# A change to a kernel

A Trainium2 kernel in raw Bass. Each change is traced through the code before it is run; then its result is given, and at the end why.

## The inputs

From the reference program:

~~~python
kernel_name = 'mk_seq_postln_d2_jaxref_r8_347a53'
~~~

The reference program's inputs, by name, type and shape:

~~~text
L0_attn_x: float32 [16, 256, 128]
L0_attn_ln1_g: float32 [128]
L0_attn_ln1_b: float32 [128]
L0_attn_w_qkv: float32 [128, 384]
L0_attn_b_qkv: float32 [384]
L0_attn_w_out: float32 [128, 128]
L0_attn_b_out: float32 [128]
L0_attn_ln2_g: float32 [128]
L0_attn_ln2_b: float32 [128]
L0_attn_w1: float32 [128, 512]
L0_attn_b1: float32 [512]
L0_attn_w2: float32 [512, 128]
L0_attn_b2: float32 [128]
L0_ffn_gate_weight: float32 [8, 128]
L0_ffn_w1: float32 [8, 512, 128]
L0_ffn_b1: float32 [8, 512]
L0_ffn_w2: float32 [8, 128, 512]
L0_ffn_b2: float32 [8, 128]
L1_attn_Wq: float32 [128, 128]
L1_attn_Wk: float32 [128, 128]
L1_attn_Wv: float32 [128, 128]
L1_attn_Wo: float32 [128, 128]
L1_attn_bo: float32 [128]
L1_ffn_gate_w: float32 [128, 8]
L1_ffn_w1: float32 [8, 128, 512]
L1_ffn_b1: float32 [8, 512]
L1_ffn_w2: float32 [8, 512, 128]
L1_ffn_b2: float32 [8, 128]
~~~

## The kernel

This version passes the check below. Parts that the changes do not touch are left out, as marked.

~~~python
import concourse.bass as bass
from concourse import mybir
from contextlib import ExitStack
P = 128
NB, TB, C = 16, 256, 128
T = NB * TB
NT = T // P
H, HD = 16, 8
BK = 64
E, F = 8, 512
FB = F // P
CT = 512
NC_ = T // CT
EPS = 1e-5
NEG = -1e30
KEEP_FROM = 4 * 128 * 6
ALU = mybir.AluOpType
ACT = mybir.ActivationFunctionType
AX = mybir.AxisListType
F32 = mybir.dt.float32
F32R = mybir.dt.float32r
F16 = mybir.dt.float16
# ... lines 23 to 26 left out
    def __init__(self, eng, sem, per, b):
        self.eng, self.sem, self.per, self.b, self.n = eng, sem, per, b, 0
    def inc(self, ins):
        ins.then_inc(self.sem, 1)
        self.n += 1
    def wait(self):
        self.eng.wait_ge(self.sem, self.b * self.per + self.n)
    def link(self, ins):
        self.inc(ins)
        self.wait()
class Turn:
    def __init__(self, i, off):
        self.n, self.p, self.half = i * 2 + off, off % 2, i + off // 2
        self.first = isinstance(i, int) and i * 2 + off < 1
        self.early = isinstance(i, int) and i * 2 + off < 2
def wait(eng, sem, value):
    if isinstance(value, int) and value <= 0:
        return
    eng.wait_ge(sem, value)
def settle(eng, passed):
    eng.sem_inc(passed, 1)
class Mem:
    def __init__(self, nc, ctx, tag):
        self.nc, self.ctx, self.tag, self.sems = nc, ctx, tag, []
        ctx.callback(self.clear)
    def clear(self):
        if self.sems:
            self.nc.clear_and_free_semaphores(self.sems)
            self.nc.all_engine_barrier()
    def sb(self, name, shape, dt=F32):
        return self.ctx.enter_context(self.nc.sbuf_tensor(f"{self.tag}__{name}", shape, dt))
    def ps(self, name, shape, dt=F32):
        return self.ctx.enter_context(self.nc.psum_tensor(f"{self.tag}__{name}", shape, dt))
    def sem(self, name):
        self.sems.append(self.nc.alloc_semaphore(f"{self.tag}__{name}"))
        return self.sems[-1]
PACKS = {
# ... lines 64 to 71 left out
def numbers(shape):
    n = 1
    for v in shape:
        n *= v
    return n
# ... lines 77 to 79 left out
    at, views = 0, {}
# ... lines 81 to 89 left out
class Split:
    def __init__(self, m, keep, w1, w2):
        n = w1.shape[1]
        size = min(n, 2048)
        self.stage = m.sb("stage", [P, 2, size])
        self.landed = [m.sem("landed0"), m.sem("landed1")]
        self.high_done, self.low_done = m.sem("split_high"), m.sem("split_low")
        self.parts = []
        for src, high, low in ((w1, keep["w1h"], keep["w1l"]), (w2, keep["w2h"], keep["w2l"])):
            for c in range(n // size):
                s = slice(c * size, (c + 1) * size)
                self.parts.append((src[:, s], high[:, s], low[:, s]))
    def load(self, sp):
        for c, (src, _, _) in enumerate(self.parts):
            wait(sp, self.low_done, c - 1)
            sp.dma_start(self.stage[:, c % 2], src).then_inc(self.landed[c % 2], 16)
    def high(self, act):
        for c, (_, high, _) in enumerate(self.parts):
            act.wait_ge(self.landed[c % 2], 16 * (c // 2 + 1))
            act.activation(high, self.stage[:, c % 2], ACT.Copy).then_inc(self.high_done, 1)
    def low(self, eng):
        for c, (_, high, low) in enumerate(self.parts):
            eng.wait_ge(self.high_done, c + 1)
            eng.tensor_tensor(low, self.stage[:, c % 2], high.bitcast(F32),
                              ALU.subtract).then_inc(self.low_done, 1)
def skewed(eng, n, step):
    step(Turn(0, 0), None, None)
    step(Turn(0, 1), Turn(0, 0), None)
    with eng.Fori(0, n // 2 - 1) as i:
        for off in (1, 2):
            step(Turn(i, off + 1), Turn(i, off), Turn(i, off - 1))
    last = n // 2 - 1
    step(None, Turn(last, 1), Turn(last, 0))
    step(None, None, Turn(last, 1))
def straight(n, step):
    turns = [Turn(0, s) for s in range(n)] + [None, None]
    for s in range(n + 2):
        step(turns[s], turns[s - 1] if s > 0 else None, turns[s - 2] if s > 1 else None)
# ... lines 128 to 137 left out
def parts_0(step):
    for s in range(NB + STAGES_0 - 1):
        for part in PARTS_0:
            for what, stage, k in part:
                if what == "lift":
                    if s > 0:
                        step(what, s - 1, k)
                elif 0 <= s - stage < NB:
                    step(what, s - stage, k)
def attention_0(nc, d, keep, w1, w2):
    with ExitStack() as ctx:
# ... lines 149 to 176 left out
        S = m.ps("S", [P, 2, 512])
        ST = m.ps("ST", [P, 2, 512])
        OT = m.ps("OT", [P, 512])
        MI = m.ps("MI", [P, 512])
        WA = m.ps("WA", [P, 512])
        WB = m.ps("WB", [P, 512])
        MT = MI[:, 0:256].bitcast(F16).rearrange("p (a b) -> p a b", a=4)
# ... lines 184 to 213 left out
        LOADS = 10
        split = Split(m, keep, w1, w2)
        def rows_landed(eng, n):
            eng.wait_ge(x_first if n < 2 else x_rest, 16)
# ... lines 218 to 220 left out
        @block.sync
        def _(sp):
            sp.dma_start(x[:, 0:4, :], d["x"][:, 0:4, :]).then_inc(x_first, 16)
            for dst, src in ((a32[:], d["a32"]), (ident[:], d["ident"]), (a16[:], d["a16"]), (abf[:], d["abf"]),
                             (bo[:], d["b_out"].to_broadcast([P, C])), (bv[:], d["b_v"]),
                             (ks[0][:, :, 0:BK], d["kpad"]), (ks[1][:, :, 0:BK], d["kpad"]),
                             (ks[2][:, :, 0:BK], d["kpad"]),
                             (keep["gate0"][:], d["gate0"])):
                sp.dma_start(dst, src).then_inc(loaded, 16)
            sp.dma_start(x[:, 4:NT, :], d["x"][:, 4:NT, :]).then_inc(x_rest, 16)
            split.load(sp)
        @block.gpsimd
        def _(pool):
            pool.memset(half[:], -0.5)
            for v in va:
                pool.memset(v[:], 0.0)
            pool.memset(hT[:, 0:BK], 0.0)
            pool.memset(mpad[:], 0.0).then_inc(cleared, 1)
            pool.wait_ge(cleared, 1)
            for v in va:
                pool.memset(v[:, :, :, HD:HD + 1], 1.0).then_inc(cleared, 1)
            pool.wait_ge(cleared, 4)
            pool.wait_ge(loaded, 16 * LOADS)
            def step(what, n, k):
                if what == "stats":
                    pool.wait_ge(var_done, n + 1)
                    settle(pool, passed_pool)
                    t = Tally(pool, pool_ln, 1, n)
                    t.link(pool.tensor_scalar(rstd[:], mv[:, :, 1], EPS, 1.0, ALU.add, ALU.mult))
                    pool.tensor_tensor(rstd[:], rstd[:], half[:], ALU.pow).then_inc(rstd_done, 1)
                if what == "norm":
                    rows_landed(pool, n)
                    for a in range(2):
                        ins = pool.tensor_tensor(keep["xs"][:, 2 * n + a, :], x[:, 2 * n + a, :], bo[:], ALU.add)
                    ins.then_inc(xb_done, 1)
                if what == "weights":
                    for u in (2 * k, 2 * k + 1):
                        pool.wait_ge(exp_done, n * 8 + u + 1)
                        settle(pool, passed_pool)
                        v = pt[:, u % 4, :].rearrange("p (a i) -> p a i", a=8)
                        pool.affine_select(out=v, in_=v, compare_op=ALU.is_ge, fill=0.0, base=BK,
                                           pattern=[[0, 8], [1, BK]],
                                           channel_multiplier=-1).then_inc(causal_done, 1)
            parts_0(step)
            split.low(pool)
        @block.scalar
        def _(act):
            act.wait_ge(loaded, 16 * LOADS)
            act.wait_ge(cleared, 4)
            def step(what, n, k):
                if what == "lift":
                    act.wait_ge(lift_full, n + 1)
                    if n < NB:
                        ins = act.activation(hT[:, BK:BK + TB], WA[:, 0:TB], ACT.Identity, scale=g1, bias=s1)
                    if n >= 4:
                        ins = act.activation(aT[:], WA[:, TB:2 * TB], ACT.Copy)
                    ins.then_inc(lift_free, 1)
                if what == "qk":
                    act.wait_ge(qk_full, n + 1)
                    for a in range(2):
                        ins = act.activation(high[:, a, :], WA[:, a * TB:(a + 1) * TB], ACT.Identity,
                                             bias=cols[:, 2 + a:3 + a])
                    ins.then_inc(high_done, 1)
                if what == "proj":
                    act.wait_ge(proj_full, n * 4 + k + 1)
                    rows2 = (WA, WB)[k % 2][:].rearrange("p (a i) -> p a i", a=2)
                    if k < 2:
                        wait(act, mt_free, n * 2 - 2)
                        ins = act.activation(qs[n % 2][:, 2 * k:2 * k + 2, :], rows2, ACT.Copy)
                    else:
                        wait(act, st_full, n * 8 - 16)
                        ins = act.activation(ks[n % 3][:, 2 * k - 4:2 * k - 2, BK:BK + TB], rows2,
                                             ACT.Identity, bias=cols[:, 5:6])
                    ins.then_inc(proj_free, 1)
                if what == "weights":
                    for u in (2 * k, 2 * k + 1):
                        act.wait_ge(st_full, n * 8 + u + 1)
                        wait(act, pv_done, n * 8 + u - 3)
                        act.activation(pt[:, u % 4, :], ST[:, u % 2, :], ACT.Exp, scale=scale).then_inc(exp_done, 1)
                if what == "copy":
                    act.wait_ge(pv_done, n * 8 + 4 * k + 4)
                    wait(act, back_full, n * 2 - 1 + k)
                    act.activation(ots[:, k, :], OT[:], ACT.Copy).then_inc(ot_free, 1)
            parts_0(step)
            split.high(act)
# ... lines 306 to 382 left out
            def mi_taken(shifts, backs):
                wait(pe, mt_free, shifts)
                wait(pe, back_free, backs)
# ... lines 386 to 482 left out
ORDER_M = [("post0", ()), ("stats", ()), ("norm", ()), ("hidden", (0, 1)), ("hidden", (2, 3)),
           ("post1", ()), ("down", (0, 1)), ("pre", ()), ("low1", ()), ("down", (2, 3)), ("post2", ()),
           ("low0", ())]
def experts(nc, tag, keep, d, n_exp, gelu, norm_first=False, transposed=False, gates=None, out=None):
    with ExitStack() as ctx:
        m = Mem(nc, ctx, tag)
        E_ = n_exp
# ... lines 490 to 495 left out
        acc = m.sb("acc", [P, 2, CT])
        half = m.sb("half", [P, 8])
        st = m.sb("st", [P, 4, 6])
        mv = m.sb("mv", [P, 4, 2])
        rstd = m.sb("rstd", [P, 4])
        r = m.sb("r", [P, 4, C])
        xn = m.sb("xn", [P, 4, C]) if norm_first else r
        if transposed:
            xT = m.sb("xT", [P, CT])
        if norm_first:
            st0 = m.sb("st0", [P, 4, 6])
            mv0 = m.sb("mv0", [P, 4, 2])
            rstd0 = m.sb("rstd0", [P, 4])
            hn = m.sb("hn", [P, 4, C])
            h2 = m.sb("h2", [P, CT])
        else:
            tmp = m.sb("tmp", [P, CT])
            G = [m.sb(f"G{p}", [P, E_, CT]) for p in range(2)]
            g8 = [m.sb(f"g8{p}", [E_, CT]) for p in range(2)]
        HB = m.ps("HB", [P, 4, CT])
        YB = m.ps("YB", [P, 2, CT])
        PB = m.ps("PB", [P, CT])
        QB = m.ps("QB", [P, CT])
        loaded, half_set = m.sem("loaded"), m.sem("half_set")
        g_in = [m.sem(f"g_in{p}") for p in range(2)]
        ln0 = m.sem("ln0")
        var0_done, rstd0_done, pool0 = m.sem("var0_done"), m.sem("rstd0_done"), m.sem("pool0")
        hn_done = m.sem("hn_done")
        qb_full, qb_free = m.sem("qb_full"), m.sem("qb_free")
        xh_done, xl_done = m.sem("xh_done"), m.sem("xl_done")
        h_full, h_free = m.sem("h_full"), m.sem("h_free")
        hi_done, lo_done = m.sem("hi_done"), m.sem("lo_done")
        y_full, y_free = m.sem("y_full"), m.sem("y_free")
        comb = m.sem("comb")
        acc_done = m.sem("acc_done")
        pb_full, pb_free = m.sem("pb_full"), m.sem("pb_free")
        ln1 = m.sem("ln1")
        var_done, rstd_done, pool1 = m.sem("var_done"), m.sem("rstd_done"), m.sem("pool1")
        passed_pool, passed_dve = m.sem("passed_pool"), m.sem("passed_dve")
        xn_done, xa_done = m.sem("xn_done"), m.sem("xa_done")
        xTh_done, xTl_done = m.sem("xTh_done"), m.sem("xTl_done")
        stored = m.sem("stored")
        jobs = 3 if transposed else 1
        loads = [(b1[:], d["b1"]), (cols[:], d["cols"]), (b2[:], d["b2"])]
        ago = min(2, E_)
        def par(turn, e):
            return e % ago
        all_f = tuple(range(FB))
        order = [(what, 0, f) for what, f in ORDER_M]
        if E_ > 1:
            order = [("pre", 0, all_f)]
            for e in range(E_):
                order += [("hidden", e + 1, all_f), ("down", e, all_f)]
                if e == 0:
                    order += [("post0", 0, all_f), ("norm", 0, all_f)]
        def chunk(t, turn):
            return t[:, ds(turn.n * CT, CT)]
        def parts_of(step):
            def go(pre, main, post):
                for what, k, fs in order:
                    ahead = what in ("stats", "pre", "low0") or (what == "hidden" and k == E_)
                    t = pre if ahead else main if what in ("hidden", "down") else post
                    if t:
                        step(what, t, k % E_, fs)
            return go
        block = ctx.enter_context(nc.Block())
        @block.sync
        def _(sp):
            for dst, src in loads:
                sp.dma_start(dst, src).then_inc(loaded, 16)
            def step(what, t, k, fs):
                if what == "pre" and gates is not None:
                    if not t.early:
                        sp.wait_ge(acc_done, t.n - 1)
                    src = gates[:, ds(t.n * CT, CT)]
                    sp.dma_start(g8[t.p][:], src).then_inc(g_in[t.p], 16)
                    sp.dma_start(G[t.p][:], src[None, :, :].to_broadcast([P, E_, CT])).then_inc(g_in[t.p], 16)
                if what == "norm" and out is not None:
                    sp.wait_ge(xn_done, t.n + 1)
                    sp.dma_start(out[:, ds(t.n * 4, 4), :], xn[:]).then_inc(stored, 16)
            skewed(sp, NC_, parts_of(step))
            if out is not None:
                sp.wait_ge(stored, 16 * NC_)
        @block.gpsimd
        def _(pool):
            pool.memset(half[:], -0.5).then_inc(half_set, 1)
            pool.wait_ge(half_set, 1)
            def step(what, t, k, fs):
                if what == "stats":
                    pool.wait_ge(var0_done, t.n + 1)
                    settle(pool, passed_pool)
                    c = Tally(pool, pool0, 1, t.n)
                    c.link(pool.tensor_scalar(rstd0[:], mv0[:, :, 1], EPS, 1.0, ALU.add, ALU.mult))
                    pool.tensor_tensor(rstd0[:], rstd0[:], half[:, 0:4], ALU.pow).then_inc(rstd0_done, 1)
                if what == "low0":
                    pool.wait_ge(xh_done, t.n + 1)
                    pool.tensor_tensor(chunk(keep["xl"], t), h2[:], chunk(keep["xh"], t).bitcast(F32),
                                       ALU.subtract).then_inc(xl_done, 1)
                if what == "low1":
                    pool.wait_ge(xTh_done, t.n + 1)
                    pool.tensor_tensor(chunk(keep["xl"], t), xT[:], chunk(keep["xh"], t).bitcast(F32),
                                       ALU.subtract).then_inc(xTl_done, 1)
                if what == "post0":
                    pool.wait_ge(var_done, t.n + 1)
                    settle(pool, passed_pool)
                    c = Tally(pool, pool1, 1, t.n)
                    c.link(pool.tensor_scalar(rstd[:], mv[:, :, 1], EPS, 1.0, ALU.add, ALU.mult))
                    pool.tensor_tensor(rstd[:], rstd[:], half[:, 0:4], ALU.pow).then_inc(rstd_done, 1)
                if what == "norm" and out is None:
                    pool.wait_ge(xn_done, t.n + 1)
                    settle(pool, passed_pool)
                    pool.tensor_copy(keep["xa"][:, ds(t.n * 4, 4), :], xn[:]).then_inc(xa_done, 1)
            skewed(pool, NC_, parts_of(step))
        @block.scalar
        def _(act):
            act.wait_ge(loaded, 16 * len(loads))
            def step(what, t, k, fs):
                if what == "pre" and norm_first:
                    act.wait_ge(qb_full, t.n + 1)
                    if not t.first:
                        act.wait_ge(xl_done, t.n)
                    act.activation(h2[:], QB[:], ACT.Identity, scale=cols[:, 0:1],
                                   bias=cols[:, 1:2]).then_inc(qb_free, 1)
                    act.wait_ge(qb_free, t.n + 1)
                    act.activation(chunk(keep["xh"], t), h2[:], ACT.Copy).then_inc(xh_done, 1)
                if what == "hidden":
                    j, q = t.n * E_ + k, par(t, k)
                    new = isinstance(j, int) and j < ago
                    for f in fs:
                        act.wait_ge(h_full, j * 4 + f + 1)
                        if f == 0 and not new:
                            act.wait_ge(lo_done, (j - ago) * 2 + 2)
                        act.activation(hf[:, q, f], HB[:, f], gelu,
                                       bias=b1[:, k * FB + f:k * FB + f + 1]).then_inc(h_free, 1)
                        if f % 2:
                            act.wait_ge(h_free, j * 4 + f + 1)
                            if f == 1 and not new:
                                act.wait_ge(y_full, j - ago + 1)
                            act.activation(hh[:, q, f - 1:f + 1], hf[:, q, f - 1:f + 1],
                                           ACT.Copy).then_inc(hi_done, 1)
                if what == "down" and norm_first and fs[-1] == FB - 1:
                    act.wait_ge(y_full, t.n + 1)
                    act.activation(acc[:, t.p], YB[:, 0], ACT.Identity, bias=cols[:, 2:3]).then_inc(y_free, 1)
                if what == "post1":
                    act.wait_ge(pb_full, t.n * jobs + 2)
                    if not t.first:
                        act.wait_ge(xTl_done, t.n)
                        act.wait_ge(pb_full, t.n * jobs)
                    act.activation(xT[:], PB[:], ACT.Copy).then_inc(pb_free, 1)
                    act.wait_ge(pb_free, t.n * jobs + 2)
                    act.activation(chunk(keep["xh"], t), xT[:], ACT.Copy).then_inc(xTh_done, 1)
            skewed(act, NC_, parts_of(step))
        @block.vector
        def _(dve):
            def step(what, t, k, fs):
                x1 = lambda a: keep["x1"][:, ds(t.n * 4 + a, 1), :].rearrange("p a c -> p (a c)")
                if what == "stats":
                    c = Tally(dve, ln0, 11, t.n)
                    for a in range(4):
                        c.inc(dve.bn_stats(st0[:, a, :], x1(a)))
                    c.wait()
                    settle(dve, passed_dve)
                    for a in range(4):
                        ins = dve.bn_aggr(mv0[:, a, :], st0[:, a, :])
                        ins.then_inc(var0_done, 1) if a == 3 else c.inc(ins)
                if what == "pre" and norm_first:
                    if not t.first:
                        dve.wait_ge(qb_full, t.n)
                    dve.wait_ge(rstd0_done, t.n + 1)
                    c = Tally(dve, ln0, 11, t.n)
                    c.n = 7
                    for a in range(4):
                        c.inc(dve.tensor_scalar(hn[:, a, :], x1(a), mv0[:, a, 0:1], rstd0[:, a:a + 1],
                                                ALU.subtract, ALU.mult))
                if what == "hidden":
                    j, q = t.n * E_ + k, par(t, k)
                    for f in fs[::2]:
                        dve.wait_ge(hi_done, j * 2 + f // 2 + 1)
                        if f == 0 and not (isinstance(j, int) and j < ago):
                            dve.wait_ge(y_full, j - ago + 1)
                        dve.tensor_tensor(hl[:, q, f:f + 2], hf[:, q, f:f + 2], hh[:, q, f:f + 2].bitcast(F32),
                                          ALU.subtract).then_inc(lo_done, 1)
                if what == "down" and not norm_first:
                    j, q = t.n * E_ + k, par(t, k)
                    dve.wait_ge(y_full, j + 1)
                    c = Tally(dve, comb, E_ - 2, t.n)
                    c.n = k - 1
                    if k == 0:
                        dve.wait_ge(g_in[t.p], (t.half + 1) * 32)
                        dve.tensor_tensor(acc[:, t.p], YB[:, q], G[t.p][:, k], ALU.mult).then_inc(y_free, 1)
                        dve.wait_ge(y_free, j + 1)
                        dve.wait_ge(qb_full, t.n + 1)
                        dve.tensor_tensor(acc[:, t.p], acc[:, t.p], QB[:], ALU.add).then_inc(qb_free, 1)
                        dve.wait_ge(qb_free, t.n + 1)
                    else:
                        dve.tensor_tensor(tmp[:], YB[:, q], G[t.p][:, k], ALU.mult).then_inc(y_free, 1)
                        dve.wait_ge(y_free, j + 1)
                        ins = dve.tensor_tensor(acc[:, t.p], acc[:, t.p], tmp[:], ALU.add)
                        if k < E_ - 1:
                            c.link(ins)
                        else:
                            ins.then_inc(acc_done, 1)
                if what == "post0":
                    dve.wait_ge(pb_full, t.n * jobs + 1)
                    res = keep["xs" if norm_first else "xa"]
                    if not t.first:
                        if out is None:
                            dve.wait_ge(xa_done, t.n)
                        else:
                            dve.wait_ge(stored, t.n * 16)
                    dve.tensor_tensor(r[:], PB[:].rearrange("p (a c) -> p a c", a=4),
                                      res[:, ds(t.n * 4, 4), :], ALU.add).then_inc(pb_free, 1)
                    dve.wait_ge(pb_free, t.n * jobs + 1)
                    c = Tally(dve, ln1, 10, t.n)
                    for a in range(4):
                        c.inc(dve.bn_stats(st[:, a, :], r[:, a, :]))
                    c.wait()
                    settle(dve, passed_dve)
                    for a in range(4):
                        ins = dve.bn_aggr(mv[:, a, :], st[:, a, :])
                        ins.then_inc(var_done, 1) if a == 3 else c.inc(ins)
                if what == "norm":
                    c = Tally(dve, ln1, 10, t.n)
                    c.n = 7
                    if transposed and not t.first:
                        dve.wait_ge(pb_full, t.n * jobs)
                    dve.wait_ge(rstd_done, t.n + 1)
                    for a in range(4):
                        ins = dve.tensor_scalar(xn[:, a, :], r[:, a, :], mv[:, a, 0:1], rstd[:, a:a + 1],
                                                ALU.subtract, ALU.mult)
                        ins.then_inc(xn_done, 1) if a == 3 else c.inc(ins)
                if what == "post2":
                    dve.wait_ge(pb_full, t.n * jobs + 3)
                    dve.tensor_copy(keep["logits"][:, ds(t.n * 4, 4), :],
                                    PB[:, 0:4 * E].rearrange("p (a e) -> p a e", a=4)).then_inc(pb_free, 1)
            skewed(dve, NC_, parts_of(step))
        @block.tensor
        def _(pe):
            def split_product(dst, wh, wl, xh, xl, first, last):
                pe.matmul(dst, wh, xh, start=first, stop=False)
                pe.matmul(dst, wh, xl, start=False, stop=False)
                return pe.matmul(dst, wl, xh, start=False, stop=last)
            def step(what, t, k, fs):
                if what == "pre" and norm_first:
                    pe.wait_ge(ln0, (t.n + 1) * 11)
                    if not t.first:
                        pe.wait_ge(qb_free, t.n)
                    for a in range(4):
                        ins = pe.transpose(QB[:, a * P:(a + 1) * P], hn[:, a, :], keep["ident"][:])
                    ins.then_inc(qb_full, 1)
                if what == "hidden":
                    j = t.n * E_ + k
                    if fs[0] == 0 and norm_first:
                        pe.wait_ge(xh_done, t.n + 1)
                        pe.wait_ge(xl_done, t.n + 1)
                    for f in fs:
                        if not (isinstance(j, int) and j < 1):
                            pe.wait_ge(h_free, j * 4 + f - 3)
                        s = slice((k * FB + f) * P, (k * FB + f + 1) * P)
                        split_product(HB[:, f], keep["w1h"][:, s], keep["w1l"][:, s], chunk(keep["xh"], t),
                                      chunk(keep["xl"], t), True, True).then_inc(h_full, 1)
                if what == "down":
                    j, q = t.n * E_ + k, par(t, k)
                    if fs[0] == 0 and not (isinstance(j, int) and j < ago):
                        pe.wait_ge(y_free, j - ago + 1)
                    for f in fs:
                        if f % 2 == 0:
                            pe.wait_ge(lo_done, j * 2 + f // 2 + 1)
                        s = slice((k * FB + f) * P, (k * FB + f + 1) * P)
                        ins = split_product(YB[:, q], keep["w2h"][:, s], keep["w2l"][:, s], hh[:, q, f],
                                            hl[:, q, f], f == 0, f == FB - 1)
                    if fs[-1] == FB - 1:
                        ins.then_inc(y_full, 1)
                    if k == 0 and not norm_first:
                        pe.wait_ge(loaded, 16 * len(loads))
                        pe.wait_ge(g_in[t.p], (t.half + 1) * 32)
                        if not t.first:
                            pe.wait_ge(qb_free, t.n)
                        pe.matmul(QB[:], b2[:], g8[t.p][:], start=True, stop=True).then_inc(qb_full, 1)
                if what == "post0":
                    if norm_first:
                        pe.wait_ge(y_free, t.n + 1)
                    else:
                        pe.wait_ge(acc_done, t.n + 1)
                    if not t.first:
                        pe.wait_ge(pb_free, t.n * jobs)
                    for a in range(4):
                        ins = pe.transpose(PB[:, a * P:(a + 1) * P], acc[:, t.p, a * P:(a + 1) * P],
                                           keep["ident"][:])
                    ins.then_inc(pb_full, 1)
                if what == "post1":
                    pe.wait_ge(xn_done, t.n + 1)
                    pe.wait_ge(pb_free, t.n * jobs + 1)
                    for a in range(4):
                        ins = pe.transpose(PB[:, a * P:(a + 1) * P], xn[:, a, :], keep["ident"][:])
                    ins.then_inc(pb_full, 1)
                if what == "post2":
                    pe.wait_ge(pb_free, t.n * jobs + 2)
                    for a in range(4):
                        ins = pe.matmul(PB[:, a * E:(a + 1) * E], xT[:, a * P:(a + 1) * P],
                                        keep["gate0"][:], start=True, stop=True)
                    ins.then_inc(pb_full, 1)
            skewed(pe, NC_, parts_of(step))
def threshold(nc, keep, gates_dram, w1, w2):
    with ExitStack() as ctx:
        m = Mem(nc, ctx, "t")
        N = NT * E
        L = keep["logits"][:].rearrange("p a e -> p (a e)")
        Ls = m.sb("Ls", [P, N])
        below = m.sb("below", [P, 3, N])
        ones = m.sb("ones", [P, P])
        cnt = m.sb("cnt", [P, 3])
        neg = m.sb("neg", [P, 1])
        sign = m.sb("sign", [P, 1])
        rank = m.sb("rank", [P, 1])
        bits = m.sb("bits", [P, 3])
        bit = m.sb("bit", [P, 1])
        bits_u = m.sb("bits_u", [P, 3], U32)
        found = m.sb("found", [P, 1], U32)
        cand = m.sb("cand", [P, 3], U32)
        fits = m.sb("fits", [P, 3])
        taken = m.sb("taken", [P, 1])
        add = m.sb("add", [P, 1], U32)
        kth = m.sb("kth", [P, 1])
        gt = m.sb("gt", [P, N])
        gT = m.sb("gT", [P, 2, P])
        CP = m.ps("CP", [P, 512])
        TP = m.ps("TP", [P, 512])
        split = Split(m, keep, w1, w2)
        own = m.sem("own")
        counted, summed = m.sem("counted"), m.sem("summed")
        turned, copied, sent = m.sem("turned"), m.sem("copied"), m.sem("sent")
        block = ctx.enter_context(nc.Block())
        TURNS, EACH = 5, 3
        PAIRS = TURNS * EACH
        @block.vector
        def _(dve):
            t = Tally(dve, own, 0, 0)
            dve.memset(ones[:], 1.0)
            for k in range(3):
                dve.memset(bits[:, k:k + 1], float((k + 1) * 2 ** 29))
            t.link(dve.memset(found[:], 0))
            t.link(dve.tensor_copy(bits_u[:], bits[:]))
            dve.tensor_scalar(below[:, 0], L, 0.0, None, ALU.is_lt, ALU.add, accum_out=cnt[:, 0:1]).then_inc(counted, 1)
            dve.wait_ge(summed, 1)
            t.link(dve.tensor_scalar(neg[:], CP[:, 0:1], float(KEEP_FROM), None, ALU.is_ge))
            t.link(dve.tensor_scalar(sign[:], neg[:], -2.0, 1.0, ALU.mult, ALU.add))
            t.link(dve.tensor_scalar(rank[:], neg[:], float(T * E - 2 * KEEP_FROM + 1), float(KEEP_FROM - 1),
                                     ALU.mult, ALU.add))
            t.link(dve.tensor_scalar(Ls[:], L, sign[:], None, ALU.mult))
            def count(n):
                for k in range(n):
                    ins = dve.tensor_scalar(below[:, k], Ls[:], cand[:, k:k + 1].bitcast(F32), None, ALU.is_lt,
                                            ALU.add, accum_out=cnt[:, k:k + 1])
                ins.then_inc(counted, 1)
            first = t.n
            with dve.Fori(0, TURNS) as i:
                t = Tally(dve, own, 7 * EACH, i)
                t.n = first
                for u in range(EACH):
                    t.link(dve.tensor_tensor(cand[:], found[:].to_broadcast([P, 3]), bits_u[:], ALU.bitwise_or))
                    count(3)
                    t.link(dve.tensor_copy(bit[:], bits[:, 0:1]))
                    t.link(dve.tensor_scalar(bits[:], bits[:], 0.25, None, ALU.mult))
                    t.link(dve.tensor_copy(bits_u[:], bits[:]))
                    dve.wait_ge(summed, i * EACH + u + 2)
                    t.link(dve.tensor_scalar(fits[:], CP[:, 0:3], rank[:], None, ALU.is_le, ALU.add,
                                             accum_out=taken[:]))
                    t.link(dve.tensor_scalar(add[:], taken[:], bit[:], None, ALU.mult))
                    t.link(dve.tensor_tensor(found[:], found[:], add[:], ALU.bitwise_or))
            t = Tally(dve, own, 0, 0)
            t.n = first + 7 * PAIRS
            t.link(dve.tensor_scalar(cand[:, 0:1], found[:], 1, None, ALU.bitwise_or))
            count(1)
            dve.wait_ge(summed, PAIRS + 2)
            t.link(dve.tensor_scalar(add[:], CP[:, 0:1], rank[:], None, ALU.is_le))
            t.link(dve.tensor_tensor(found[:], found[:], add[:], ALU.bitwise_or))
            t.link(dve.tensor_tensor(kth[:], found[:].bitcast(F32), sign[:], ALU.mult))
            Let = L.rearrange("p (t e) -> p e t", e=E)
            dve.scalar_tensor_tensor(out=gt[:].rearrange("p (e t) -> p e t", e=E), in0=Let, scalar=kth[:],
                                     in1=Let, op0=ALU.is_ge, op1=ALU.mult).then_inc(counted, 1)
            dve.wait_ge(turned, 1)
            dve.tensor_copy(gT[:].rearrange("p a b -> p (a b)"), TP[:, 0:N]).then_inc(copied, 1)
        @block.tensor
        def _(pe):
            def sum_up(n):
                pe.matmul(CP[:, 0:n], ones[:], cnt[:, 0:n], start=True, stop=True).then_inc(summed, 1)
            pe.wait_ge(counted, 1)
            sum_up(1)
            with pe.Fori(0, TURNS) as i:
                for u in range(EACH):
                    pe.wait_ge(counted, i * EACH + u + 2)
                    sum_up(3)
            pe.wait_ge(counted, PAIRS + 2)
            sum_up(1)
            pe.wait_ge(counted, PAIRS + 3)
            for a in range(2):
                ins = pe.transpose(TP[:, a * P:(a + 1) * P], gt[:, a * P:(a + 1) * P], keep["ident"][:])
            ins.then_inc(turned, 1)
        @block.sync
        def _(sp):
            split.load(sp)
            sp.wait_ge(copied, 1)
            rows = gates_dram.rearrange("e (t j) -> (e t) j", j=P).rearrange("(a p) j -> p a j", p=P)
            sp.dma_start(rows, gT[:]).then_inc(sent, 16)
            sp.wait_ge(sent, 16)
        @block.scalar
        def _(act):
            split.high(act)
        @block.gpsimd
        def _(pool):
            split.low(pool)
# ... lines 908 to 912 left out
LH, GH = 4, 12
GW = GH * HD
def attention_1(nc, d, keep, gates, w1, w2):
    with ExitStack() as ctx:
# ... lines 917 to 920 left out
        same_head, before, gate1 = f32["same_head"][0:GW], f32["before"], f32["gate1"]
# ... lines 922 to 974 left out
        SS = m.ps("SS", [P, 2, 512])
        OT = m.ps("OT", [P, 512])
        MI = m.ps("MI", [P, 512])
        W1 = m.ps("W1", [P, 512])
        WG = m.ps("WG", [P, 2, 512])
        W3 = m.ps("W3", [P, 512])
        MT = MI[:, 0:P // 2].bitcast(F16)
        names = ("loaded cleared copied xb_done w1_full w1_free high_done wg_full wg_free "
                 "feat_own first_heads kn_done keys_done qd_done qe_done qn_done ss_full ss_free mx_own mpad_done "
                 "mi_full mi_free pv_done ot_free norm_own ctx_own w3_full w3_free r_own var_done "
                 "pool_ln rstd_done xn_done xa_done xh_done xl_done lg_own ld_done le_done gt_done sent "
# ... lines 986 to 989 left out
        def ready(eng):
            eng.wait_ge(s["loaded"], 16 * len(loads))
            eng.wait_ge(s["cleared"], 3)
        ahead = ("fetch", "copy", "xT", "project", "wide", "features", "queries", "qT")
        behind = ("turn", "mix", "norm", "next", "router", "rank", "gates")
        def parts_of(act):
            def go(pre, main, post):
                for what, k in ORDER_1:
                    t = pre if what in ahead else post if what in behind else main
                    if t:
                        act(what, t, k)
            return go
        block = ctx.enter_context(nc.Block())
        @block.sync
        def _(sp):
            for dst, src in loads:
                sp.dma_start(dst, src).then_inc(s["loaded"], 16)
            def part(what, t, k):
                if what == "fetch":
                    if not t.early:
                        sp.wait_ge(s["split_low"], t.n - 1)
                    for a, (src, _, _) in enumerate(split_to):
                        sp.dma_start(stage[:, t.p, a], src[:, ds(t.n * share, share)]).then_inc(s["landed%d" % t.p], 16)
                if what == "gates":
                    sp.wait_ge(s["w3_free"], t.n * 5 + 5)
                    for a in range(2):
                        sp.dma_start(gates[:, ds(t.n * TB + a * P, P)],
                                     gT[a * E:(a + 1) * E, :]).then_inc(s["sent"], 16)
            skewed(sp, NB, parts_of(part))
            sp.wait_ge(s["sent"], 32 * NB)
        @block.gpsimd
        def _(pool):
            pool.memset(half[:], -0.5)
            for v in va:
                pool.memset(v[:], 0.0)
            for v in ob:
                pool.memset(v[:], 0.0)
            pool.memset(mpad[:], 0.0).then_inc(s["cleared"], 1)
            pool.wait_ge(s["cleared"], 1)
            for a in range(2):
                pool.memset(va[a][:, :, :, HD:HD + 1], 1.0)
                pool.memset(gv[a][:, :, GW:GW + 1], 1.0).then_inc(s["cleared"], 1)
            ready(pool)
            def part(what, t, k):
                if what == "copy":
                    if not t.early:
                        pool.wait_ge(s["w1_full"], (t.n - 2) * 3 + 1)
                        pool.wait_ge(s["xn_done"], t.n - 1)
                    settle(pool, s["passed_pool"])
                    pool.tensor_copy(xs[t.p][:], keep["xa"][:, ds(t.n * 2, 2), :]).then_inc(s["copied"], 1)
                    pool.wait_ge(s["copied"], t.n + 1)
                    for a in range(2):
                        ins = pool.tensor_tensor(xb[t.p][:, a, :], xs[t.p][:, a, :], bo[:], ALU.add)
                    ins.then_inc(s["xb_done"], 1)
                if what == "split":
                    pool.wait_ge(s["split_high"], t.n + 1)
                    for a, (_, w_high, w_low) in enumerate(split_to):
                        cut = ds(t.n * share, share)
                        ins = pool.tensor_tensor(w_low[:, cut], stage[:, t.p, a], w_high[:, cut].bitcast(F32),
                                                 ALU.subtract)
                    ins.then_inc(s["split_low"], 1)
                if what == "mix":
                    pool.wait_ge(s["var_done"], t.n + 1)
                    settle(pool, s["passed_pool"])
                    c = Tally(pool, s["pool_ln"], 1, t.n)
                    c.link(pool.tensor_scalar(rstd[:], mv[:, :, 1], EPS, 1.0, ALU.add, ALU.mult))
                    pool.tensor_tensor(rstd[:], rstd[:], half[:], ALU.pow).then_inc(s["rstd_done"], 1)
                if what == "next":
                    pool.wait_ge(s["xh_done"], t.n + 1)
                    xh = keep["xh"][:, ds(t.n * TB, TB)]
                    pool.tensor_tensor(keep["xl"][:, ds(t.n * TB, TB)], x3T[:], xh.bitcast(F32),
                                       ALU.subtract).then_inc(s["xl_done"], 1)
                if what == "norm":
                    pool.wait_ge(s["xn_done"], t.n + 1)
                    settle(pool, s["passed_pool"])
                    pool.tensor_copy(keep["xa"][:, ds(t.n * 2, 2), :], xn[:]).then_inc(s["xa_done"], 1)
            skewed(pool, NB, parts_of(part))
        @block.scalar
        def _(act):
            ready(act)
            def part(what, t, k):
# ... lines 1071 to 1136 left out
                if what == "gates":
# ... lines 1138 to 1140 left out
                    act.activation(gT[:], W3[0:2 * E, 0:P], ACT.Copy).then_inc(s["w3_free"], 1)
            skewed(act, NB, parts_of(part))
        @block.vector
        def _(dve):
            ready(dve)
            heads = lambda v: v.rearrange("p a (h e) -> p a h e", e=HD)
            def part(what, t, k):
# ... lines 1148 to 1200 left out
                    c.link(dve.tensor_scalar(den[:], cx[:, :, GW], 1e-6, None, ALU.add))
                    c.link(dve.reciprocal(rinv[:], den[:]))
                    if not t.first:
                        dve.wait_ge(s["mi_full"], t.n * 6 - 2)
                    for u in range(3):
                        ins = dve.scalar_tensor_tensor(out=ctxn[:, u], in0=cx[:, u, 0:GW], scalar=rinv[:, u:u + 1],
                                                       in1=same_head[:], op0=ALU.mult, op1=ALU.mult)
                    ins.then_inc(s["mi_free"], 1)
                if what == "back":
                    o4 = MI[:, 0:P].rearrange("p (h e) -> p h e", e=32)
                    dve.wait_ge(s["mi_full"], t.n * 6 + 5 + k)
                    c = Tally(dve, s["norm_own"], 2, t.n)
                    c.n = k
                    c.link(dve.reciprocal(rc[:, k, :], o4[:, :, HD]))
                    dve.tensor_tensor(ob[t.p][:, k, 0:LH * HD].rearrange("p (h e) -> p h e", e=HD),
                                      o4[:, :, 0:HD], rc[:, k, :, None].to_broadcast([P, LH, HD]),
                                      ALU.mult).then_inc(s["mi_free"], 1)
                if what == "mix":
                    dve.wait_ge(s["w3_full"], t.n * 5 + 2)
                    dve.wait_ge(s["xb_done"], t.n + 1)
                    dve.tensor_tensor(r[:], W3[:, 0:TB].rearrange("p (a c) -> p a c", a=2), xb[t.p][:],
                                      ALU.add).then_inc(s["w3_free"], 1)
                    dve.wait_ge(s["w3_free"], t.n * 5 + 2)
                    c = Tally(dve, s["r_own"], 3, t.n)
                    for a in range(2):
                        c.inc(dve.bn_stats(st[:, a, :], r[:, a, :]))
                    c.wait()
                    settle(dve, s["passed_dve"])
                    c.inc(dve.bn_aggr(mv[:, 0, :], st[:, 0, :]))
                    dve.bn_aggr(mv[:, 1, :], st[:, 1, :]).then_inc(s["var_done"], 1)
                if what == "norm":
                    if not t.first:
                        dve.wait_ge(s["xa_done"], t.n)
                        dve.wait_ge(s["w3_full"], t.n * 5)
                    dve.wait_ge(s["rstd_done"], t.n + 1)
                    for a in range(2):
                        ins = dve.tensor_scalar(xn[:, a, :], r[:, a, :], mv[:, a, 0:1], rstd[:, a:a + 1],
                                                ALU.subtract, ALU.mult)
                    ins.then_inc(s["xn_done"], 1)
                if what == "router":
                    dve.wait_ge(s["w3_full"], t.n * 5 + 4)
                    c = Tally(dve, s["lg_own"], 9, t.n)
                    dve.tensor_copy(lg[:], W3[:, 0:2 * E].rearrange("p (a e) -> p a e", a=2)).then_inc(s["w3_free"], 1)
                    dve.wait_ge(s["w3_free"], t.n * 5 + 4)
                    c.link(dve.tensor_reduce(lm[:], lg[:], AX.X, ALU.max))
                    dve.tensor_tensor(ld[:], lg[:], lm[:, :, None].to_broadcast([P, 2, E]),
                                      ALU.subtract).then_inc(s["ld_done"], 1)
                if what == "rank":
                    c = Tally(dve, s["lg_own"], 9, t.n)
                    c.n = 1
                    other = lg[:, :, None, :].to_broadcast([P, 2, E, E])
                    own = lg[:, :, :, None].to_broadcast([P, 2, E, E])
                    c.inc(dve.tensor_tensor(gtr[:], other, own, ALU.is_gt))
                    c.link(dve.tensor_tensor(eqr[:], other, own, ALU.is_equal))
                    c.link(dve.tensor_tensor(eqr[:], eqr[:], before[:, None, :, :].to_broadcast([P, 2, E, E]),
                                             ALU.mult))
                    c.link(dve.tensor_tensor(gtr[:], gtr[:], eqr[:], ALU.add))
                    c.link(dve.tensor_reduce(rank[:], gtr[:], AX.X, ALU.add))
                    dve.wait_ge(s["le_done"], t.n + 1)
                    c.link(dve.scalar_tensor_tensor(out=sel[:], in0=rank[:], scalar=2.0, in1=le[:],
                                                    op0=ALU.is_lt, op1=ALU.mult))
                    c.link(dve.tensor_reduce(gsum[:], sel[:], AX.X, ALU.add))
                if what == "gates":
                    c = Tally(dve, s["lg_own"], 9, t.n)
                    c.n = 8
                    c.link(dve.reciprocal(grec[:], gsum[:]))
                    if not t.first:
                        dve.wait_ge(s["w3_full"], t.n * 5)
                    dve.tensor_tensor(gt[:], sel[:], grec[:, :, None].to_broadcast([P, 2, E]),
                                      ALU.mult).then_inc(s["gt_done"], 1)
            skewed(dve, NB, parts_of(part))
        @block.tensor
        def _(pe):
            ready(pe)
            def job(full, free, per, t, k):
                if not (t.first and k == 0):
                    pe.wait_ge(s[free], t.n * per + k)
                return lambda ins: ins.then_inc(s[full], 1)
            def heads_in_turn(product, mask, n, count):
                for hb in range(2):
                    if hb:
                        ins.then_inc(s["first_heads"], 1)
                        pe.wait_ge(s["first_heads"], count)
                    for b in range(2):
                        product(2 * b + hb, SS[:, b, hb * 2 * P:hb * 2 * P + n], hb == 0)
                    for b in range(2):
                        ins = pe.matmul(SS[:, b, hb * 2 * P:hb * 2 * P + n], identb[:], mask, start=False,
                                        stop=(hb == 1), skip_group_check=True)
                return ins
            def part(what, t, k):
                if what == "xT":
                    done = job("w1_full", "w1_free", 3, t, 0)
                    pe.wait_ge(s["copied"], t.n + 1)
                    for a in range(2):
                        ins = pe.transpose(W1[:, a * P:(a + 1) * P], xs[t.p][:, a, :], keep["ident"][:])
                    done(ins)
                if what == "project":
                    done = job("w1_full", "w1_free", 3, t, 1)
                    pe.matmul(W1[:, 0:TB], wql[:], xT[:], start=True, stop=True)
                    done(pe.matmul(W1[:, TB:2 * TB], wkl[:], xT[:], start=True, stop=True))
                if what == "wide":
                    done = job("wg_full", "wg_free", 1, t, 0)
                    for a in range(2):
                        ins = pe.matmul(WG[:, a, 0:2 * GW + C], xT[:, a * P:(a + 1) * P], wg[:],
                                        start=True, stop=True)
                    done(ins)
                if what == "qT":
                    done = job("w1_full", "w1_free", 3, t, 2)
                    pe.wait_ge(s["qn_done"], t.n + 1)
                    for a in range(2):
                        ins = pe.transpose(W1[0:GW, a * P:(a + 1) * P], qn[:, a, :], keep["ident"][:])
                    done(ins)
                if what == "scores":
                    pe.wait_ge(s["w1_free"], t.n * 3 + 2)
                    done = job("ss_full", "ss_free", 4, t, k)
                    n = P * (k + 1)
                    def product(g, dst, first):
                        rows = slice(32 * g, 32 * g + 32)
                        pe.matmul(dst, qs[t.p][rows, k * P:(k + 1) * P], ks[t.p][rows, 0:n], start=first,
                                  stop=False, skip_group_check=True)
                    done(heads_in_turn(product, causal[:, 1 - k:2, :], n, t.n * 4 + k + 1))
                if what == "shift":
                    done = job("mi_full", "mi_free", 6, t, 2 * k)
                    pe.wait_ge(s["mpad_done"], t.n * 2 + k + 1)
                    done(pe.transpose(MT, mpad[:, k].rearrange("p g r -> p (g r)"), ident16[:]))
                if what == "weights":
                    pe.wait_ge(s["mi_free"], t.n * 6 + 2 * k + 1)
                    done = job("ss_full", "ss_free", 4, t, 2 + k)
                    def product(g, dst, first):
                        rows = slice(32 * g, 32 * g + 32)
                        for w in range(k + 1):
                            pe.matmul(dst[:, w * P:(w + 1) * P], ks[t.p][rows, w * P:(w + 1) * P], q2[rows, k],
                                      start=first and w == 0, stop=False, skip_group_check=True)
                    done(heads_in_turn(product, causalT[:, 1 - k:2, :], P * (k + 1),
                                       t.n * 4 + 3 + k))
                if what == "values":
                    pe.wait_ge(s["ss_free"], t.n * 4 + 3 + k)
                    if k or not t.first:
                        pe.wait_ge(s["ot_free"], t.n * 2 + k)
                    for g in range(LH):
                        for w in range(k + 1):
                            ins = pe.matmul(OT[32 * g:32 * g + 32, k * P:(k + 1) * P], va[t.p][:, w, g, :],
                                            pt[:, k, g, w * P:(w + 1) * P],
                                            start=(w == 0), stop=(w == k))
                    ins.then_inc(s["pv_done"], 1)
                if what == "context":
                    done = job("mi_full", "mi_free", 6, t, 1)
                    pe.wait_ge(s["wg_free"], t.n + 1)
                    n = GW + 1
                    dst = [MI[0:GW, u * n:(u + 1) * n] for u in range(3)]
                    kf_, gv_ = kf[t.p], gv[t.p]
                    pe.matmul(dst[0], kf_[0:BK, 0], gv_[0:BK, 0], start=True, stop=True)
                    pe.matmul(dst[1], kf_[:, 0], gv_[:, 0], start=True, stop=True)
                    pe.matmul(dst[2], kf_[:, 0], gv_[:, 0], start=True, stop=False)
                    done(pe.matmul(dst[2], kf_[0:BK, 1], gv_[0:BK, 1], start=False, stop=True))
                if what == "linear":
                    done = job("mi_full", "mi_free", 6, t, 3)
                    pe.wait_ge(s["w1_free"], t.n * 3 + 3)
                    for b in range(1, 4):
                        a, v = b // 2, b % 2
                        ins = pe.matmul(MI[v * BK:(v + 1) * BK, a * GW:(a + 1) * GW],
                                        qT[t.p][:, b * BK:(b + 1) * BK], ctxn[:, b - 1], start=True, stop=True)
                    done(ins)
# ... lines 1364 to 1391 left out
                if what == "gates":
                    done = job("w3_full", "w3_free", 5, t, 4)
                    pe.wait_ge(s["gt_done"], t.n + 1)
                    done(pe.transpose(W3[0:2 * E, 0:P], gt[:].rearrange("p a e -> p (a e)"), keep["ident"][:]))
            skewed(pe, NB, parts_of(part))
def program(nc, d, out):
    gates0 = nc.dram_tensor("gates0", [E, T], F32, kind="Internal").ap()
    gates1 = nc.dram_tensor("gates1", [E, T], F32, kind="Internal").ap()
# ... lines 1400 to 1422 left out
def heads_to_rows(w, rows, copies=(0, 1, 2)):
    import numpy as np
    lead = w.shape[:-1]
    out = np.zeros(lead + (rows, 4, 32), w.dtype)
    v = w.reshape(lead + (rows, 4, HD))
    for r in copies:
        out[..., HD * r:HD * r + HD] = v
    return out.reshape(lead + (rows, P))
# ... lines 1431 to 1459 left out
def pack(name, arrays):
    import numpy as np
    return np.concatenate([arrays[part].reshape(P, -1) for part, _ in PACKS[name][1]], 1)
# ... lines 1463 to 1513 left out
def kernel(**inputs):
# ... lines 1515 to 1519 left out
    for name, a in layout({k: np.asarray(v) for k, v in inputs.items()}).items():
        a = np.ascontiguousarray(a)
        arrays[name] = a
        d[name] = nc.dram_tensor(name, a.shape, mybir.dt.from_np(a.dtype), kind="ExternalInput").ap()
    tokens = "s (t p) c -> p (s t) c"
    d["x"] = d["x"].rearrange(tokens, p=P)
    out = nc.dram_tensor("out", (NB, TB, C), F32, kind="ExternalOutput").ap()
# ... lines 1527 to 1529 left out
~~~

## The check

Each version is built for the chip and then run in the instruction-level simulator with its race detector on. The run must end, and the outputs must be finite and agree with the reference within bounds. A version can fail by a data race, a semaphore race, a deadlock, NaN or inf, wrong values, a read of memory that it has not written, or a refusal by the build. The simulator fills memory that was never written with NaN and refuses most reads of bytes that still belong to an earlier tile. The race detector takes semaphore waits and drains, with what follows from them, as order. Queue order serves between TensorE's matmuls and transposes, except in the row-tile case below; on another engine it does not order a compute instruction's write after an earlier compute instruction's read, whatever the distance. It also counts as data races, when nothing orders them, two engines on one PSUM bank and 32-partition quadrant, reads included; two matmuls from different row tiles of one tiling mode into one bank and quadrant; and two Pool instructions in which different Q7 cores both read or both write the same 16 partitions, the cores being counted from each operand's start partition. A wait on an engine's compute instruction covers its earlier compute instructions. Most reads of SBUF or PSUM bytes last written under another tensor's name are refused, padding included.

## Change 1, to the kernel above

~~~diff
--- before.py
+++ after.py
@@ -1278,9 +1278,6 @@
                 return lambda ins: ins.then_inc(s[full], 1)
             def heads_in_turn(product, mask, n, count):
                 for hb in range(2):
-                    if hb:
-                        ins.then_inc(s["first_heads"], 1)
-                        pe.wait_ge(s["first_heads"], count)
                     for b in range(2):
                         product(2 * b + hb, SS[:, b, hb * 2 * P:hb * 2 * P + n], hb == 0)
                     for b in range(2):
~~~

### Trace

1. The diff has one hunk, in `heads_in_turn` of `attention_1`. It drops `if hb:`, `ins.then_inc(s["first_heads"], 1)` and `pe.wait_ge(s["first_heads"], count)`. It touches semaphore `first_heads`, PSUM tensor `SS` (two banks, `[P, 2, 512]`) and the order between the `hb` = 0 and `hb` = 1 halves. Parameter `count` stays, now unused.

2. Does the removed increment leave a stranded waiter? The printed increment and wait on `first_heads` were both in this hunk, both on TensorE. The callers pass counts `t.n * 4 + k + 1` and `t.n * 4 + 3 + k`: 1 to 4 for turn 0, 5 to 8 for turn 1, 61 to 64 for turn 15, one per call. With both gone, no printed wait remains on that name. Some lines of `part` in the scalar and vector blocks are left out, so an unseen waiter cannot be excluded, but none is shown. No deadlock follows from the printed lines.

3. Does the completion signal still hold? `heads_in_turn` returns `ins`, the last mask matmul of `hb` = 1, and `done` puts `ss_full` on it. In the old code the increment of `first_heads` sat on the `hb` = 0 mask matmul, a different instruction. `ss_full` is thus unchanged: 4 per turn.

4. By hand, `scores`, turn 0, k = 0, n = 128. `hb` = 0 issues `product(0, SS[:, 0, 0:128], True)` and `product(2, SS[:, 1, 0:128], True)`, with `rows = slice(32 * g, 32 * g + 32)`: partitions 0-31 into bank 0 and 64-95 into bank 1. Two masks follow with `identb[:]`, into columns 0:128 of each bank. `hb` = 1 issues g = 1 (partitions 32-63) into `SS[:, 0, 256:384]` and g = 3 (96-127) into `SS[:, 1, 256:384]`, then two masks.

5. Which row tiles meet in a bank? The operands are 32 rows high, so the row tile comes from their start partition: 0 and 32 for bank 0, 64 and 96 for bank 1. Each output has 128 partitions, hence all four quadrants. The columns are disjoint, but the PSUM page of the Trainium skill counts the collision by bank and quadrant, not by address, and says two writes from different row tiles of one mode into one bank must be synchronised by software. g = 0 against g = 1 in bank 0 is such a pair, and g = 2 against g = 3 in bank 1.

6. Within one half, is there a pair? g = 0 and g = 2 go to different banks, so no. In `weights` with k = 1 the `w` loop repeats the same `rows`, so the same row tile. Those close.

7. Can something else order the halves? The `ss_free` wait in `job` and the `w1_free` or `mi_free` wait come before the call, at entry, not between halves. The only wait between halves was on `first_heads`. It followed the mask, and a wait on an engine's compute instruction covers its earlier compute instructions, so g = 0 and g = 2 had ended before g = 1 started.

8. Does the full-height mask between the halves supply order by itself? It spans all 128 rows, so it belongs to another tiling mode than the 32-row products. Queue order serves between TensorE instructions, except across row tiles of one mode in one bank and quadrant, and the pair in question is itself such a pair. The tensor engine page does describe matmuls as starting and completing in program order, but it also shows matmuls in distinct row tiles running concurrently, starts about 4 ns apart; that completion order does not stop their writes overlapping in one bank. Whether the mask bridges the two in the detector is not settled by the printed lines; this is the remaining doubt.

9. Middle and last trips: turn 7, k = 1, n = 256 uses columns 0:256 and 256:512 with the same row tiles; turn 15 repeats it. `weights` has the same pairs. The exposure is on every call, the first in turn 0.

10. Values: `start` is true only in `hb` = 0, so the bits of the whole bank are cleared once and `hb` = 1 overwrites its own clear columns, then the mask adds. Queue order alone gives the same numbers in the simulator, so wrong values are not the first sign.

11. Weighing: no hang and no changed arithmetic is visible. The certain loss is the only wait between different row tiles writing one bank and quadrant. The forecast is a PSUM bank conflict reported as a data race at the first `scores` call, with some chance that the interposed mask matmul counts as order.

Verdict before the run: it fails with a data race (chance of passing: 22 in 100).

### Result

The version failed with a data race.

~~~text
PsumBankConflict: PSUM bank conflict (core 0): PE WRITE(b__SS) and the earlier PE WRITE(b__SS) both use PSUM bank 0, partitions 0-31, and nothing orders them: the earlier instruction is PE instruction #5828 and engine PE is only synchronized with PE instructions through #5825. PSUM collision: two Tensor Engine matmuls from different row tiles (stationary operands at SBUF partitions 0 and 32, tiling mode 32x128) write the same PSUM bank quadrant (partitions 0-127 and 0-127) without ordering. The PE array runs different row tiles of one tiling mode concurrently; on trn2 this is NRT error 1004 (PSUM_COLLISION) at 4 or more fp32 columns per matmul and silently wrong sums at 1-2 columns.
Prior Instruction I-12547 :  PE Matmult wait:S[b__w1_free]>=2 out=[dt.float32@b__SS_set:[[1024, 128], [1, 128]]] in=[dt.float16@b__ks0_set:[[256, 32], [1, 128]], dt.float16@b__qs0_set:[[256, 32], [1, 128]]] start_tensor_calc=True stop_tensor_calc=False tile_size=(32, 128) tile_position=(0, 0) 
Current Instruction I-12551 :  PE Matmult out=[dt.float32@b__SS_set+256:[[1024, 128], [1, 128]]] in=[dt.float16@b__ks0_set+8192:[[256, 32], [1, 128]], dt.float16@b__qs0_set+8192:[[256, 32], [1, 128]]] start_tensor_calc=False stop_tensor_calc=False tile_size=(32, 128) tile_position=(32, 0) 
~~~

## Why change 1 failed

Another version passed the same check. Against the failing version:

~~~diff
--- before.py
+++ after.py
@@ -573,7 +573,7 @@
                 if what == "norm" and out is not None:
                     sp.wait_ge(xn_done, t.n + 1)
                     sp.dma_start(out[:, ds(t.n * 4, 4), :], xn[:]).then_inc(stored, 16)
-            skewed(sp, NC_, parts_of(step))
+            straight(NC_, parts_of(step))
             if out is not None:
                 sp.wait_ge(stored, 16 * NC_)
         @block.gpsimd
@@ -605,7 +605,7 @@
                     pool.wait_ge(xn_done, t.n + 1)
                     settle(pool, passed_pool)
                     pool.tensor_copy(keep["xa"][:, ds(t.n * 4, 4), :], xn[:]).then_inc(xa_done, 1)
-            skewed(pool, NC_, parts_of(step))
+            straight(NC_, parts_of(step))
         @block.scalar
         def _(act):
             act.wait_ge(loaded, 16 * len(loads))
@@ -644,7 +644,7 @@
                     act.activation(xT[:], PB[:], ACT.Copy).then_inc(pb_free, 1)
                     act.wait_ge(pb_free, t.n * jobs + 2)
                     act.activation(chunk(keep["xh"], t), xT[:], ACT.Copy).then_inc(xTh_done, 1)
-            skewed(act, NC_, parts_of(step))
+            straight(NC_, parts_of(step))
         @block.vector
         def _(dve):
             def step(what, t, k, fs):
@@ -728,7 +728,7 @@
                     dve.wait_ge(pb_full, t.n * jobs + 3)
                     dve.tensor_copy(keep["logits"][:, ds(t.n * 4, 4), :],
                                     PB[:, 0:4 * E].rearrange("p (a e) -> p a e", a=4)).then_inc(pb_free, 1)
-            skewed(dve, NC_, parts_of(step))
+            straight(NC_, parts_of(step))
         @block.tensor
         def _(pe):
             def split_product(dst, wh, wl, xh, xl, first, last):
@@ -795,7 +795,7 @@
                         ins = pe.matmul(PB[:, a * E:(a + 1) * E], xT[:, a * P:(a + 1) * P],
                                         keep["gate0"][:], start=True, stop=True)
                     ins.then_inc(pb_full, 1)
-            skewed(pe, NC_, parts_of(step))
+            straight(NC_, parts_of(step))
 def threshold(nc, keep, gates_dram, w1, w2):
     with ExitStack() as ctx:
         m = Mem(nc, ctx, "t")
@@ -1278,6 +1278,9 @@
                 return lambda ins: ins.then_inc(s[full], 1)
             def heads_in_turn(product, mask, n, count):
                 for hb in range(2):
+                    if hb:
+                        ins.then_inc(s["first_heads"], 1)
+                        pe.wait_ge(s["first_heads"], count)
                     for b in range(2):
                         product(2 * b + hb, SS[:, b, hb * 2 * P:hb * 2 * P + n], hb == 0)
                     for b in range(2):
~~~

In `heads_in_turn` the change removes `ins.then_inc(s["first_heads"], 1)` and `pe.wait_ge(s["first_heads"], count)`. For `hb` = 0, `product(0, ...)` takes rows 0-31 and writes `SS[:, 0, 0:n]`: I-12547, `tile_position=(0, 0)`, first columns of the bank. For `hb` = 1, `product(1, ...)` takes rows 32-63 and writes `SS[:, 0, 256:256 + n]`: I-12551, `tile_position=(32, 0)`, `b__SS_set+256`. Both have `tile_size=(32, 128)` and write partitions 0-127 of bank 0, so their disjoint columns do not help.

The message states the deciding rule: different row tiles of one tiling mode run concurrently. It finds TensorE synchronized with its own instructions only through #5825, while the earlier matmul is #5828. The mask matmuls queued between the halves therefore did not order the pair.

The sixth hunk puts the increment and the wait back. The increment sits on the last mask matmul of the first half, and a wait on it covers that engine's earlier instructions, so the first row tiles have finished before the second start. This orders the two row tiles rather than silencing the check.

A chip may be harmed: the PSUM page and the message both give error 1004 at 4 or more fp32 columns per matmul for unordered row tiles, and these write 128. Neither gives a measurement with full-height matmuls queued between the two, as the masks are here.

The trace in hindsight. Step 5 decided it: row tiles 0 and 32 meeting in bank 0 over all four quadrants. Step 7 rightly found the removed wait to be the only one between the halves. The doubt left in step 8, whether the mask matmul between the halves counts as order, is settled by the message: it does not. Step 10's claim about the simulator's numbers was not run, because the check stopped at the conflict. Step 2 noted that left-out lines might hold another waiter; none came into play before the conflict.

To carry over. When a TensorE self-wait is removed, list the row tile, bank and quadrant of the matmuls on both sides; for the race detector, different row tiles of one tiling mode in one bank and quadrant need a completion wait or an explicit drain between them, even with disjoint columns and another matmul queued between.
